# Semaphore waits thinned in the four-layer graph-network kernel: mask loads, the shared output buffer, and the first fill and tanh of each trip

A Trainium2 kernel in raw Bass, reviewed for correctness before it was run.

## The reference

~~~python
import numpy as np
import jax
import jax.numpy as jnp
def _softmax(x, axis=-1):
    return jax.nn.softmax(x, axis=axis)
def _gelu(x):
    return jax.nn.gelu(x, approximate=True)
def _silu(x):
    return jax.nn.silu(x)
def _sigmoid(x):
    return jax.nn.sigmoid(x)
def _layernorm(x, axis=-1, eps=1e-05):
    m = jnp.mean(x, axis=axis, keepdims=True)
    v = jnp.var(x, axis=axis, keepdims=True)
    return (x - m) / jnp.sqrt(v + eps)
def _scatter_add(tgt, idx, src, axis=0):
    return tgt.at[idx].add(src)
def _segment_sum(src, seg, n):
    return jax.ops.segment_sum(src, seg, n)
kernel_name = 'mk_adj_resnorm_d4_adj_r2_f11c4b'
def setup_inputs(seed: int=0):
    np.random.seed(seed)
    _w = jnp.asarray
    def _rec_inputs():
        import jax
        import jax.numpy as jnp
        _gk = jax.random.key(seed)
        x = -0.003407 + 1.001 * jax.random.normal(jax.random.fold_in(_gk, 1), (8, 1024, 64), jnp.float32)
        _w = (1.0 + jnp.arange(1024, dtype=jnp.float32)) ** (-0.5)
        _w = _w / _w.mean()
        _pij = jnp.clip(0.00390625 * _w[:, None] * _w[None, :], 0.0, 1.0)
        _a = jax.random.uniform(jax.random.fold_in(_gk, 2), (8, 1024, 1024)) < _pij
        _a = jnp.logical_or(_a, jnp.swapaxes(_a, -1, -2))
        _a = jnp.logical_or(_a, jnp.eye(1024, dtype=bool))
        _af = _a.astype(jnp.float32)
        _af = _af * jax.random.uniform(jax.random.fold_in(_gk, 3), (8, 1024, 1024), jnp.float32, 0.05, 0.999994)
        adj = _af
        _nm = jnp.ones((8, 1024), dtype=bool)
        nodemask = jnp.where(_nm, 1.0, 0.0).astype(jnp.float32)
        return (x, adj, nodemask)
    x, adj, nodemask = _rec_inputs()
    def _L0_gnn_setup():
        import jax, jax.numpy as jnp
        import numpy as np
        B, N, H = (4, 256, 64)
        key = jax.random.key(seed)
        ks = jax.random.split(key, 11)
        s = 0.05
        return {'t': jnp.float32(0.5), 'h': jax.random.normal(ks[0], (B, N, H), dtype=jnp.float32), 'adjacency': jax.random.uniform(ks[1], (B, N, N), dtype=jnp.float32), 'W1': jax.random.normal(ks[2], (2 * H, H), dtype=jnp.float32) * s, 'b1': jax.random.normal(ks[3], (H,), dtype=jnp.float32) * s, 'W2': jax.random.normal(ks[4], (H, H), dtype=jnp.float32) * s, 'b2': jax.random.normal(ks[5], (H,), dtype=jnp.float32) * s, 'E1': jax.random.normal(ks[6], (2 * H, H), dtype=jnp.float32) * s, 'be1': jax.random.normal(ks[7], (H,), dtype=jnp.float32) * s, 'E2': jax.random.normal(ks[8], (H, 1), dtype=jnp.float32) * s, 'be2': jax.random.normal(ks[9], (1,), dtype=jnp.float32) * s}
    _L0_gnn_all = _L0_gnn_setup()
    _L0_gnn_in = {k: v for k, v in _L0_gnn_all.items() if k in ('t', 'W1', 'b1', 'W2', 'b2', 'E1', 'be1', 'E2', 'be2')}
    del _L0_gnn_all
    def _L1_gnn_setup():
        import jax, jax.numpy as jnp
        import numpy as np
        key = jax.random.key(seed)
        k1, k2, k3, k4 = jax.random.split(key, 4)
        B, N, F_in, F_out = (8, 2048, 64, 64)
        stdv = 1.0 / np.sqrt(F_out)
        inputs = jax.random.normal(k1, (B, N, F_in), dtype=jnp.float32)
        adj = jax.random.uniform(k2, (B, N, N), dtype=jnp.float32)
        weight = jax.random.uniform(k3, (F_in, F_out), minval=-stdv, maxval=stdv, dtype=jnp.float32)
        bias = jax.random.uniform(k4, (F_out,), minval=-stdv, maxval=stdv, dtype=jnp.float32)
        return {'input': inputs, 'adj': adj, 'weight': weight, 'bias': bias}
    _L1_gnn_all = _L1_gnn_setup()
    _L1_gnn_in = {k: v for k, v in _L1_gnn_all.items() if k in ('weight', 'bias')}
    del _L1_gnn_all
    def _L2_gnn_setup():
        import jax, jax.numpy as jnp
        import numpy as np
        NUM_LAYERS = 3
        IN_DIM, HID, LAT = (64, 128, 32)
        B, N = (32, 512)
        NORM_FACTOR = 1.0
        key = jax.random.key(seed)
        ks = jax.random.split(key, 8)
        x = jax.random.normal(ks[0], (B, N, IN_DIM), dtype=jnp.float32)
        adj = jax.random.uniform(ks[1], (B, N, N), dtype=jnp.float32)
        node_mask = jnp.ones((B, N, 1), dtype=jnp.float32)
        s_in = 1.0 / np.sqrt(IN_DIM)
        s_h = 1.0 / np.sqrt(HID)
        W_embed = jax.random.uniform(ks[2], (IN_DIM, HID), jnp.float32, -s_in, s_in)
        Wl = jax.random.uniform(ks[3], (NUM_LAYERS, HID, HID), jnp.float32, -s_h, s_h)
        bl = jax.random.uniform(ks[4], (NUM_LAYERS, HID), jnp.float32, -s_h, s_h)
        W_proj = jax.random.uniform(ks[5], (HID, 2 * LAT), jnp.float32, -s_h, s_h)
        b_proj = jax.random.uniform(ks[6], (2 * LAT,), jnp.float32, -s_h, s_h)
        return {'node_features': x, 'adjacency_matrix': adj, 'node_mask': node_mask, 'W_embed': W_embed, 'Wl': Wl, 'bl': bl, 'W_proj': W_proj, 'b_proj': b_proj}
    _L2_gnn_all = _L2_gnn_setup()
    _L2_gnn_in = {k: v for k, v in _L2_gnn_all.items() if k in ('W_embed', 'Wl', 'bl', 'W_proj', 'b_proj')}
    del _L2_gnn_all
    def _L3_gnn_setup():
        import jax, jax.numpy as jnp
        import numpy as np
        NORM = 1.0
        def _glorot(key, shape):
            fan_in, fan_out = shape
            lim = float(np.sqrt(6.0 / (fan_in + fan_out)))
            return jax.random.uniform(key, shape, jnp.float32, -lim, lim)
        def _gcn_layer(h, adj, W, b):
            msg = h @ W + b
            agg = jnp.einsum('bij,bjd->bid', adj, msg) / NORM
            return jax.nn.relu(agg)
        key = jax.random.key(seed)
        ks = jax.random.split(key, 12)
        B, N = (8, 1024)
        latent, hidden, out_dim = (64, 128, 64)
        inp = {'latent_features': jax.random.normal(ks[0], (B, N, latent), jnp.float32), 'adjacency_matrix': jax.random.uniform(ks[1], (B, N, N), jnp.float32), 'node_mask': jnp.ones((B, N, 1), jnp.float32), 'W0': _glorot(ks[2], (latent, hidden)), 'b0': jnp.zeros((hidden,), jnp.float32), 'W1': _glorot(ks[3], (hidden, hidden)), 'b1': jnp.zeros((hidden,), jnp.float32), 'W2': _glorot(ks[4], (hidden, hidden)), 'b2': jnp.zeros((hidden,), jnp.float32), 'Wout': _glorot(ks[5], (hidden, out_dim)), 'bout': jnp.zeros((out_dim,), jnp.float32)}
        return inp
    _L3_gnn_all = _L3_gnn_setup()
    _L3_gnn_in = {k: v for k, v in _L3_gnn_all.items() if k in ('W0', 'b0', 'W1', 'b1', 'W2', 'b2', 'Wout', 'bout')}
    del _L3_gnn_all
    return {'x': x, 'adj': adj, 'nodemask': nodemask, 'L0_gnn_t': _L0_gnn_in['t'], 'L0_gnn_W1': _L0_gnn_in['W1'], 'L0_gnn_b1': _L0_gnn_in['b1'], 'L0_gnn_W2': _L0_gnn_in['W2'], 'L0_gnn_b2': _L0_gnn_in['b2'], 'L0_gnn_E1': _L0_gnn_in['E1'], 'L0_gnn_be1': _L0_gnn_in['be1'], 'L0_gnn_E2': _L0_gnn_in['E2'], 'L0_gnn_be2': _L0_gnn_in['be2'], 'L1_gnn_weight': _L1_gnn_in['weight'], 'L1_gnn_bias': _L1_gnn_in['bias'], 'L2_gnn_W_embed': _L2_gnn_in['W_embed'], 'L2_gnn_Wl': _L2_gnn_in['Wl'], 'L2_gnn_bl': _L2_gnn_in['bl'], 'L2_gnn_W_proj': _L2_gnn_in['W_proj'], 'L2_gnn_b_proj': _L2_gnn_in['b_proj'], 'L3_gnn_W0': _L3_gnn_in['W0'], 'L3_gnn_b0': _L3_gnn_in['b0'], 'L3_gnn_W1': _L3_gnn_in['W1'], 'L3_gnn_b1': _L3_gnn_in['b1'], 'L3_gnn_W2': _L3_gnn_in['W2'], 'L3_gnn_b2': _L3_gnn_in['b2'], 'L3_gnn_Wout': _L3_gnn_in['Wout'], 'L3_gnn_bout': _L3_gnn_in['bout']}
def reference(x, adj, nodemask, L0_gnn_t, L0_gnn_W1, L0_gnn_b1, L0_gnn_W2, L0_gnn_b2, L0_gnn_E1, L0_gnn_be1, L0_gnn_E2, L0_gnn_be2, L1_gnn_weight, L1_gnn_bias, L2_gnn_W_embed, L2_gnn_Wl, L2_gnn_bl, L2_gnn_W_proj, L2_gnn_b_proj, L3_gnn_W0, L3_gnn_b0, L3_gnn_W1, L3_gnn_b1, L3_gnn_W2, L3_gnn_b2, L3_gnn_Wout, L3_gnn_bout):
    import jax
    import jax.numpy as jnp
    def _L0_gnn_ref(t, h, adjacency, W1, b1, W2, b2, E1, be1, E2, be2):
        import jax, jax.numpy as jnp
        import numpy as np
        B, N, H = (4, 256, 64)
        messages = jnp.einsum('bij,bjh->bih', adjacency, h)
        node_in = jnp.concatenate([h, messages], axis=-1)
        dh = jnp.tanh(node_in @ W1 + b1) @ W2 + b2
        hd = h.shape[-1]
        pi = h @ E1[:hd]
        pj = h @ E1[hd:]
        eh = jnp.tanh(pi[:, :, None, :] + pj[:, None, :, :] + be1)
        edge_updates = (eh @ E2)[..., 0] + be2[0]
        _ = adjacency + edge_updates
        return dh
    def _L1_gnn_ref(input, adj, weight, bias):
        import jax, jax.numpy as jnp
        import numpy as np
        support = jnp.einsum('bni,io->bno', input, weight)
        out = jnp.einsum('bnm,bmo->bno', adj, support)
        return out + bias
    def _L2_gnn_ref(node_features, adjacency_matrix, node_mask, W_embed, Wl, bl, W_proj, b_proj):
        import jax, jax.numpy as jnp
        import numpy as np
        NUM_LAYERS = 3
        IN_DIM, HID, LAT = (64, 128, 32)
        B, N = (32, 512)
        NORM_FACTOR = 1.0
        h = jnp.einsum('bni,ih->bnh', node_features, W_embed)
        for i in range(NUM_LAYERS):
            msg = jnp.einsum('bnh,hk->bnk', h, Wl[i]) + bl[i]
            agg = jnp.einsum('bnm,bmk->bnk', adjacency_matrix, msg) / NORM_FACTOR
            h = jax.nn.relu(agg)
        mean_logvar = jnp.einsum('bnh,hk->bnk', h, W_proj) + b_proj
        return mean_logvar * node_mask
    def _L3_gnn_ref(latent_features, adjacency_matrix, node_mask, W0, b0, W1, b1, W2, b2, Wout, bout):
        import jax, jax.numpy as jnp
        import numpy as np
        NORM = 1.0
        def _glorot(key, shape):
            fan_in, fan_out = shape
            lim = float(np.sqrt(6.0 / (fan_in + fan_out)))
            return jax.random.uniform(key, shape, jnp.float32, -lim, lim)
        def _gcn_layer(h, adj, W, b):
            msg = h @ W + b
            agg = jnp.einsum('bij,bjd->bid', adj, msg) / NORM
            return jax.nn.relu(agg)
        h = _gcn_layer(latent_features, adjacency_matrix, W0, b0)
        h = _gcn_layer(h, adjacency_matrix, W1, b1)
        h = _gcn_layer(h, adjacency_matrix, W2, b2)
        return (h @ Wout + bout) * node_mask
    x = _layernorm(x + _L0_gnn_ref(L0_gnn_t, x, adj, L0_gnn_W1, L0_gnn_b1, L0_gnn_W2, L0_gnn_b2, L0_gnn_E1, L0_gnn_be1, L0_gnn_E2, L0_gnn_be2), axis=-1)
    x = _layernorm(x + _L1_gnn_ref(x, adj, L1_gnn_weight, L1_gnn_bias), axis=-1)
    x = _layernorm(x + _L2_gnn_ref(x, adj, nodemask[..., None], L2_gnn_W_embed, L2_gnn_Wl, L2_gnn_bl, L2_gnn_W_proj, L2_gnn_b_proj), axis=-1)
    x = _layernorm(x + _L3_gnn_ref(x, adj, nodemask[..., None], L3_gnn_W0, L3_gnn_b0, L3_gnn_W1, L3_gnn_b1, L3_gnn_W2, L3_gnn_b2, L3_gnn_Wout, L3_gnn_bout), axis=-1)
    return x
_drawn_inputs = setup_inputs
def setup_inputs(seed=0):
    import zlib
    import numpy as np
    out = dict(_drawn_inputs(seed))
    spreads = {'L3_gnn_b0': (0.0, 0.1),
     'L3_gnn_b1': (0.0, 0.1),
     'L3_gnn_b2': (0.0, 0.8),
     'L3_gnn_bout': (0.0, 0.8)}
    factors = {}
    for name, (base, spread) in spreads.items():
        noise = np.random.default_rng([zlib.crc32(name.encode()), seed]).standard_normal(out[name].shape)
        drawn = base * np.exp(spread * noise) if base else spread * noise
        out[name] = jnp.asarray(drawn.astype(out[name].dtype))
    for name, factor in factors.items():
        out[name] = (out[name] * factor).astype(out[name].dtype)
    return out
~~~

## The kernel before

This version passed the check below.

~~~python
from contextlib import ExitStack
import numpy as np
import concourse.bass as bass
from concourse import mybir
P = 128
B, N, D, HID = 8, 1024, 64, 128
CH = N // P
HALF = N // 2
HC = CH // 2
PAIRS = B // 2
SLOTS = CH // 2
EPS = 1e-5
F32 = mybir.dt.float32
F32R = mybir.dt.float32r
ALU = mybir.AluOpType
ACT = mybir.ActivationFunctionType
AX_X = mybir.AxisListType.X
WIDE = ["ones", "ident", "w1b", "w1a", "enc1", "enc2", "dec0", "dec1", "dec2"]
NARROW = ["w2", "gcn", "proj", "dout"]
COL = {n: i * P for i, n in enumerate(WIDE)}
COL |= {n: len(WIDE) * P + i * D for i, n in enumerate(NARROW)}
N_SPLIT = len(WIDE) * P + len(NARROW) * D
COL["enc0"] = N_SPLIT
N_W = N_SPLIT + P
COL["embedT"], COL["enc0w"] = N_SPLIT, N_SPLIT + P
N_STAGE = N_SPLIT + 2 * P
N_EXACT = 2 * P
BCOL = {"enc1": 0, "enc2": 128, "dec1": 256, "dec2": 384, "w2": 512, "gcn": 576, "proj": 640, "dout": 704,
        "tanh": 768, "enc0": 769, "dec0": 770}
N_BIAS = 771
FIRST_AT, SECOND_AT, XT_AT = 7, 22, 26
LN_OF = {0: 0, 1: 1, 4: 2, 7: 3}
LIFT_OF = {2: 0, 5: 1}
MSG_OF = {2: 0, 3: 1, 5: 2, 6: 3}
LIFT_W = {2: "enc0", 5: "dec0"}
MSG_W = {2: "enc1", 3: "enc2", 5: "dec1", 6: "dec2"}
NODE_W = {1: "gcn", 4: "proj", 7: "dout"}
NARROW_K = (0, 1, 2, 5)
ORDER = [(k, s) for k in range(8) for s in range(2)]
FILLS = []
for _k, _s in ORDER:
    FILLS.append((_k, _s, "agg"))
    if _k == 1:
        FILLS.append((_k, _s, "rowsum"))
    if _k in LIFT_OF:
        FILLS.append((_k, _s, "lift"))
def graph_networks(nc: bass.Bass, x, adj_t, mask, weights, biases, out):
    with ExitStack() as ctx:
        def sb(name, shape, dt=F32):
            return ctx.enter_context(nc.sbuf_tensor(name, shape, dt))
        def sem(name):
            return ctx.enter_context(nc.semaphore(name))
        def sems(name, n):
            return [sem(f"{name}{i}") for i in range(n)]
        a_hi = [sb(f"a_hi{s}", [P, CH, N], F32R) for s in range(2)]
        a_lo = [sb(f"a_lo{s}", [P, CH, N], F32R) for s in range(2)]
        raw = sb("raw", [P, CH, N])
        stat = [sb(f"stat{s}", [P, CH, 2 * HID], F32R) for s in range(2)]
        feat_hi = sb("feat_hi", [P, N], F32R)
        feat_lo = sb("feat_lo", [P, N], F32R)
        stacked = sb("stacked", [P, N], F32R)
        rows = [sb(f"rows{s}", [P, N]) for s in range(2)]
        work = sb("work", [P, N])
        xn = [sb(f"xn{s}", [P, CH, D]) for s in range(2)]
        x_in = sb("x_in", [P, CH, D])
        spare = sb("spare", [P, CH, D])
        mk = [sb(f"mk{s}", [P, CH]) for s in range(2)]
        w_hi = sb("w_hi", [P, N_W], F32R)
        w_lo = sb("w_lo", [P, N_W - N_EXACT], F32R)
        bias = sb("bias", [P, N_BIAS])
        ln_s = sb("ln_s", [P, CH])
        ln_q = sb("ln_q", [P, CH])
        ln_d = sb("ln_d", [P, CH])
        ln_r = sb("ln_r", [P, CH])
        eps = sb("eps", [P, 1])
        stage_w = raw[:, CH - 2:CH, :].rearrange("p c n -> p (c n)")
        y = work[:, 0:HALF].rearrange("p (c d) -> p c d", d=D)
        sq = work[:, HALF:N].rearrange("p (c d) -> p c d", d=D)
        agg = [ctx.enter_context(nc.psum_tensor(f"agg{s}", [P, N], F32)) for s in range(2)]
        den = [ctx.enter_context(nc.psum_tensor(f"den{s}", [P, N], F32)) for s in range(2)]
        w_loaded = sem("w_loaded")
        w_rounded = sem("w_rounded")
        w_product = sem("w_product")
        w_ready = sem("w_ready")
        bias_loaded = sem("bias_loaded")
        x_loaded = sem("x_loaded")
        mask_loaded = sems("mask_loaded", 2)
        raw_loaded = sems("raw_loaded", SLOTS)
        out_stored = sem("out_stored")
        a_freed = sems("a_freed", 2)
        a_hi_ready = sems("a_hi_ready", SLOTS)
        a_lo_ready = sems("a_lo_ready", SLOTS)
        rows_added = sem("rows_added")
        bias_masked = sem("bias_masked")
        xb_ready = sems("xb_ready", 2)
        agg_done = sems("agg_done", 2)
        xt_done = sems("xt_done", 2)
        pre_done = sems("pre_done", 2)
        node_done = sems("node_done", 2)
        rows_done = sems("rows_done", 2)
        lift_done = sems("lift_done", 2)
        msg_done = sems("msg_done", 2)
        xt_ready = sems("xt_ready", 2)
        tanh_done = sems("tanh_done", 2)
        tanh_rounded = sems("tanh_rounded", 2)
        tanh_split = sems("tanh_split", 2)
        feat_hi_ready = sem("feat_hi_ready")
        feat_lo_ready = sem("feat_lo_ready")
        rows_ready = sems("rows_ready", 2)
        lifted = sems("lifted", 2)
        msg_biased = sems("msg_biased", 2)
        stat_hi_ready = sems("stat_hi_ready", 2)
        stat_ready = sems("stat_ready", 2)
        y_masked = sem("y_masked")
        y_done = sems("y_done", 2)
        ln_sum = sem("ln_sum")
        ln_centered = sem("ln_centered")
        ln_squared = sem("ln_squared")
        ln_sqsum = sem("ln_sqsum")
        ln_std = sem("ln_std")
        ln_rstd = sem("ln_rstd")
        ln_scaled = sem("ln_scaled")
        def wait(eng, semaphore, value):
            if not (isinstance(value, int) and value == 0):
                eng.wait_ge(semaphore, value)
        def batch(s, u):
            return u * 2 + s
        def n_agg(k, h, u):
            return u * 16 + (2 * k + h + 1)
        def n_stat(k, h, u):
            return u * 16 + (2 * k + h + 1)
        def n_node(k, u):
            return u * 4 + (LN_OF[k] + 1)
        def n_half(h, u):
            return u * 2 + (h + 1)
        def n_lift(k, h, u):
            return u * 4 + (2 * LIFT_OF[k] + h + 1)
        def n_msg(k, h, u):
            return u * 8 + (2 * MSG_OF[k] + h + 1)
        def n_ln(k, s, u):
            return u * 8 + (2 * LN_OF[k] + s + 1)
        def n_fill(k, s, kind, h, u):
            return u * (2 * len(FILLS)) + (2 * FILLS.index((k, s, kind)) + h + 1)
        def cols(h):
            return slice(h * HALF, (h + 1) * HALF)
        def per_node(a):
            return a.unsqueeze(2).to_broadcast([P, CH, D])
        def per_feature(name):
            return bias[:, BCOL[name]:BCOL[name] + D].unsqueeze(1).to_broadcast([P, CH, D])
        def stat_hi(s, k, h):
            return stat[s][:, h * HC:(h + 1) * HC, 0:D if k in NARROW_K else HID]
        def stat_lo(s, k, h):
            w = D if k in NARROW_K else HID
            return stat[s][:, h * HC:(h + 1) * HC, w:2 * w]
        def half_of(a, h):
            return a[:, h * HC:(h + 1) * HC, :]
        def feat_read(eng, k, s, kind, h, u):
            if kind == "rowsum":
                wait(eng, rows_done[s], n_half(h, u))
            elif kind == "lift":
                wait(eng, msg_done[s], n_msg(k, h, u))
            elif k == 0:
                wait(eng, pre_done[s], n_half(h, u))
            elif k in LIFT_OF:
                wait(eng, lift_done[s], n_lift(k, h, u))
            elif k in MSG_OF:
                wait(eng, msg_done[s], n_msg(k, h, u))
            else:
                wait(eng, node_done[s], n_node(k, u))
        block = ctx.enter_context(nc.Block())
        @block.sync
        def _(sp):
            def load_raw(s, u, first=False):
                b = batch(s, u)
                if not first:
                    wait(sp, a_lo_ready[0], b)
                for j in range(SLOTS):
                    if not first:
                        wait(sp, rows_added, (b - 1) * (CH - 1) + (2 * j + 1))
                        if j > 0:
                            wait(sp, a_lo_ready[j], b)
                    elif j == SLOTS - 1:
                        sp.wait_ge(w_ready, 1)
                    sp.dma_start(raw[:, 2 * j:2 * j + 2, :], adj_t[b, :, 2 * j:2 * j + 2, :]).then_inc(raw_loaded[j], 16)
            def load_x(s, u, last_s=None, last_u=None):
                if last_s is not None:
                    wait(sp, xb_ready[last_s], last_u * 4 + 1)
                    wait(sp, stat_ready[last_s], n_stat(0, 1, last_u))
                sp.dma_start(x_in[:], x[batch(s, u)]).then_inc(x_loaded, 16)
            def load_mask(s, u):
                wait(sp, y_done[s], u * 4)
                sp.dma_start(mk[s][:], mask[batch(s, u)]).then_inc(mask_loaded[s], 16)
            def store(s, u):
                wait(sp, ln_scaled, n_ln(7, s, u))
                sp.dma_start(out[batch(s, u)], spare[:]).then_inc(out_stored, 16)
            sp.dma_start(stage_w[:, 0:N_STAGE], weights).then_inc(w_loaded, 16)
            load_x(0, 0)
            sp.dma_start(bias[:], biases).then_inc(bias_loaded, 16)
            load_raw(0, 0, first=True)
            load_mask(0, 0)
            load_mask(1, 0)
            load_x(1, 0, 0, 0)
            load_raw(1, 0)
            def pair(u, more):
                if more:
                    load_raw(0, u + 1)
                    load_x(0, u + 1, 1, u)
                store(0, u)
                if more:
                    load_mask(0, u + 1)
                    load_raw(1, u + 1)
                    load_x(1, u + 1, 0, u + 1)
                store(1, u)
                if more:
                    load_mask(1, u + 1)
            with sp.Fori(0, PAIRS - 1) as u:
                pair(u, True)
            pair(PAIRS - 1, False)
            sp.wait_ge(out_stored, 16 * B)
        @block.gpsimd
        def _(pool):
            def add_rows(s, u, j):
                b = batch(s, u)
                wait(pool, raw_loaded[j], (b + 1) * 16)
                at = b * (CH - 1) + 2 * j
                if j == 0:
                    wait(pool, lifted[s], u * 4)
                    nc.gpsimd.tensor_tensor(rows[s][:], raw[:, 0], raw[:, 1], ALU.add).then_inc(rows_added, 1)
                    return
                for c in range(2):
                    wait(pool, rows_added, at - 1 + c)
                    nc.gpsimd.tensor_tensor(rows[s][:], rows[s][:], raw[:, 2 * j + c], ALU.add).then_inc(rows_added, 1)
            def take_batch(s, u):
                j = SLOTS - 1
                for i in range(j):
                    add_rows(s, u, i)
                wait(pool, a_hi_ready[j], batch(s, u) + 1)
                nc.gpsimd.tensor_tensor(a_lo[s][:, 2 * j:2 * j + 2], raw[:, 2 * j:2 * j + 2],
                                        a_hi[s][:, 2 * j:2 * j + 2].bitcast(F32), ALU.subtract).then_inc(a_lo_ready[j], 1)
                add_rows(s, u, j)
            def residual0(s, u):
                wait(pool, x_loaded, (batch(s, u) + 1) * 16)
                wait(pool, y_done[s], u * 4)
                nc.gpsimd.tensor_tensor(xn[s][:], x_in[:], per_feature("w2"), ALU.add).then_inc(xb_ready[s], 1)
            def residual(s, u, k):
                if k > 0:
                    n = u * 4 + (2 * (LN_OF[k] - 1) + s + 1)
                    wait(pool, mask_loaded[s], (u + 1) * 16)
                    wait(pool, out_stored, u * 32)
                    wait(pool, xb_ready[1 - s], n_node(k, u) + s)
                    nc.gpsimd.tensor_tensor(spare[:], per_node(mk[s][:]), per_feature("proj" if k == 1 else "dout"),
                                            ALU.mult).then_inc(bias_masked, 1)
                    pool.wait_ge(bias_masked, n)
                wait(pool, stat_ready[s], n_stat(k + 1, 1, u))
                term = per_feature("gcn") if k == 0 else spare[:]
                nc.gpsimd.tensor_tensor(xn[s][:], xn[s][:], term, ALU.add).then_inc(xb_ready[s], 1)
            pool.wait_ge(bias_loaded, 16)
            residual0(0, 0)
            take_batch(0, 0)
            residual0(1, 0)
            take_batch(1, 0)
            def pair(u, more):
                for k in (0, 1, 4):
                    for s in range(2):
                        residual(s, u, k)
                if more:
                    for s in range(2):
                        take_batch(s, u + 1)
                        residual0(s, u + 1)
            with pool.Fori(0, PAIRS - 1) as u:
                pair(u, True)
            pair(PAIRS - 1, False)
        @block.scalar
        def _(act):
            def split_adj(s, u, freed):
                b = batch(s, u)
                for j in range(SLOTS):
                    wait(act, raw_loaded[j], (b + 1) * 16)
                    if freed is not None:
                        if j < SLOTS - 1:
                            wait(act, a_freed[s], freed * (SLOTS - 1) + (j + 1))
                        else:
                            wait(act, agg_done[s], n_agg(7, 1, freed))
                    nc.scalar.activation(a_hi[s][:, 2 * j:2 * j + 2], raw[:, 2 * j:2 * j + 2], ACT.Copy).then_inc(a_hi_ready[j], 1)
            def round_x(s, u, last):
                wait(act, x_loaded, (batch(s, u) + 1) * 16)
                if last is not None:
                    wait(act, agg_done[s], n_agg(7, 1, last))
                for h in range(2):
                    nc.scalar.activation(stat_hi(s, 0, h), half_of(x_in, h), ACT.Copy).then_inc(stat_hi_ready[s], 1)
            def fill(k, s, kind, u):
                at = FILLS.index((k, s, kind))
                for h in range(2):
                    if at:
                        feat_read(act, *FILLS[at - 1], h, u)
                    else:
                        wait(act, node_done[1], u * 4)
                    if kind == "agg":
                        wait(act, agg_done[s], n_agg(k, h, u))
                        source, fn = agg[s][:, cols(h)], (ACT.Copy if k in NARROW_K else ACT.Relu)
                    elif kind == "lift":
                        wait(act, lifted[s], n_lift(k, h, u))
                        source, fn = work[:, cols(h)], ACT.Relu
                    else:
                        wait(act, rows_added, (batch(s, u) + 1) * (CH - 1))
                        source, fn = rows[s][:, cols(h)], ACT.Copy
                    nc.scalar.activation(feat_hi[:, cols(h)], source, fn).then_inc(feat_hi_ready, 1)
            def norm(k, s, u):
                i = n_ln(k, s, u)
                wait(act, ln_centered, i)
                nc.scalar.activation(sq, y, ACT.Square).then_inc(ln_squared, 1)
                wait(act, ln_sqsum, i)
                nc.scalar.activation(ln_d[:], ln_q[:], ACT.Sqrt, bias=eps[:, 0:1], scale=1.0 / D).then_inc(ln_std, 1)
                if k < 7:
                    wait(act, ln_scaled, i)
                    for h in range(2):
                        nc.scalar.activation(stat_hi(s, k + 1, h), half_of(xn[s], h), ACT.Copy).then_inc(stat_hi_ready[s], 1)
            def round_msg(k, s, u):
                for h in range(2):
                    wait(act, msg_biased[s], n_msg(k, h, u))
                    nc.scalar.activation(stat_hi(s, k + 1, h), work[:, cols(h)].rearrange("p (c n) -> p c n", n=HID),
                                         ACT.Copy).then_inc(stat_hi_ready[s], 1)
            def finish(k, s, u):
                if k == 0:
                    wait(act, node_done[1 - s], (u * 4) if s == 0 else n_node(0, u))
                    wait(act, xt_done[s], u + 1)
                    nc.scalar.activation(stacked[:], den[s][:], ACT.Copy).then_inc(xt_ready[s], 1)
                fill(k, s, "agg", u)
                if k == 0:
                    wait(act, ln_scaled, u * 8 + s)
                    for h in range(2):
                        wait(act, pre_done[s], n_half(h, u))
                        nc.scalar.activation(work[:, cols(h)], den[s][:, cols(h)], ACT.Tanh,
                                             bias=bias[:, BCOL["tanh"]:BCOL["tanh"] + 1]).then_inc(tanh_done[s], 1)
                if k == 1:
                    fill(k, s, "rowsum", u)
                    for h in range(2):
                        wait(act, rows_done[s], n_half(h, u))
                        nc.scalar.activation(rows[s][:, cols(h)], agg[s][:, cols(h)], ACT.Copy).then_inc(rows_ready[s], 1)
                if k in LIFT_OF:
                    fill(k, s, "lift", u)
                if k in MSG_OF:
                    round_msg(k, s, u)
                if k in LN_OF:
                    norm(k, s, u)
            act.wait_ge(w_rounded, 1)
            round_x(0, 0, None)
            split_adj(0, 0, None)
            act.wait_ge(bias_loaded, 16)
            round_x(1, 0, None)
            split_adj(1, 0, None)
            def pair(u, more):
                for k, s in ORDER:
                    finish(k, s, u)
                    if more and k == 7:
                        round_x(s, u + 1, u)
                        split_adj(s, u + 1, u)
            with act.Fori(0, PAIRS - 1) as u:
                pair(u, True)
            pair(PAIRS - 1, False)
        @block.vector
        def _(dve):
            def split_adj(s, u):
                b = batch(s, u)
                for j in range(SLOTS - 1):
                    wait(dve, a_hi_ready[j], b + 1)
                    nc.vector.tensor_tensor(a_lo[s][:, 2 * j:2 * j + 2], raw[:, 2 * j:2 * j + 2],
                                            a_hi[s][:, 2 * j:2 * j + 2].bitcast(F32), ALU.subtract).then_inc(a_lo_ready[j], 1)
            def split_stat(s, u, k, source):
                for h in range(2):
                    wait(dve, stat_hi_ready[s], n_stat(k, h, u))
                    nc.vector.tensor_tensor(stat_lo(s, k, h), source(h), stat_hi(s, k, h).bitcast(F32),
                                            ALU.subtract).then_inc(stat_ready[s], 1)
            def fill(k, s, kind, u):
                for h in range(2):
                    wait(dve, feat_hi_ready, n_fill(k, s, kind, h, u))
                    hi, lo = feat_hi[:, cols(h)].bitcast(F32), feat_lo[:, cols(h)]
                    if kind == "agg" and k not in NARROW_K:
                        ins = nc.vector.scalar_tensor_tensor(out=lo, in0=agg[s][:, cols(h)], scalar=0.0, in1=hi,
                                                             op0=ALU.max, op1=ALU.subtract)
                    elif kind == "lift":
                        ins = nc.vector.scalar_tensor_tensor(out=lo, in0=work[:, cols(h)], scalar=0.0, in1=hi,
                                                             op0=ALU.max, op1=ALU.subtract)
                    else:
                        source = agg[s] if kind == "agg" else rows[s]
                        ins = nc.vector.tensor_tensor(lo, source[:, cols(h)], hi, ALU.subtract)
                    ins.then_inc(feat_lo_ready, 1)
            def add_row_bias(k, s, u):
                for h in range(2):
                    if k == 2:
                        wait(dve, rows_ready[s], n_half(h, u))
                    wait(dve, lift_done[s], n_lift(k, h, u))
                    b = BCOL[LIFT_W[k]]
                    nc.vector.scalar_tensor_tensor(out=work[:, cols(h)], in0=rows[s][:, cols(h)], scalar=bias[:, b:b + 1],
                                                   in1=den[s][:, cols(h)], op0=ALU.mult, op1=ALU.add).then_inc(lifted[s], 1)
            def add_msg_bias(k, s, u):
                source = agg[s] if k in LIFT_OF else den[s]
                b = BCOL[MSG_W[k]]
                b_all = bias[:, b:b + HID].unsqueeze(1).to_broadcast([P, HC, HID])
                for h in range(2):
                    wait(dve, msg_done[s], n_msg(k, h, u))
                    nc.vector.tensor_tensor(work[:, cols(h)].rearrange("p (c n) -> p c n", n=HID),
                                            source[:, cols(h)].rearrange("p (c n) -> p c n", n=HID),
                                            b_all, ALU.add).then_inc(msg_biased[s], 1)
                split_stat(s, u, k + 1, lambda h: work[:, cols(h)].rearrange("p (c n) -> p c n", n=HID))
            def norm(k, s, u):
                i = n_ln(k, s, u)
                source = (agg if k == 0 else den)[s][:, 0:HALF].rearrange("p (c d) -> p c d", d=D)
                wait(dve, node_done[s], n_node(k, u))
                if k < 4:
                    wait(dve, xb_ready[s], n_node(k, u))
                    nc.vector.tensor_tensor(y, source, xn[s][:], ALU.add).then_inc(y_done[s], 1)
                else:
                    wait(dve, mask_loaded[s], (u + 1) * 16)
                    nc.vector.tensor_tensor(y, source, per_node(mk[s][:]), ALU.mult).then_inc(y_masked, 1)
                    wait(dve, y_masked, u * 4 + (2 * (LN_OF[k] - 2) + s + 1))
                    wait(dve, xb_ready[s], n_node(k, u))
                    nc.vector.tensor_tensor(y, y, xn[s][:], ALU.add).then_inc(y_done[s], 1)
                wait(dve, y_done[s], n_node(k, u))
                nc.vector.tensor_reduce(ln_s[:], y, AX_X, ALU.add).then_inc(ln_sum, 1)
                wait(dve, ln_sum, i)
                nc.vector.scalar_tensor_tensor(out=y, in0=per_node(ln_s[:]), scalar=-1.0 / D, in1=y,
                                               op0=ALU.mult, op1=ALU.add).then_inc(ln_centered, 1)
                wait(dve, ln_squared, i)
                nc.vector.tensor_reduce(ln_q[:], sq, AX_X, ALU.add).then_inc(ln_sqsum, 1)
                wait(dve, ln_std, i)
                nc.vector.reciprocal(ln_r[:], ln_d[:]).then_inc(ln_rstd, 1)
                wait(dve, ln_rstd, i)
                if k < 7:
                    nc.vector.tensor_tensor(xn[s][:], y, per_node(ln_r[:]), ALU.mult).then_inc(ln_scaled, 1)
                    wait(dve, ln_scaled, i)
                    split_stat(s, u, k + 1, lambda h: half_of(xn[s], h))
                else:
                    wait(dve, out_stored, batch(s, u) * 16)
                    for r in range(2):
                        wait(dve, xb_ready[r], n_node(7, u))
                    nc.vector.tensor_tensor(spare[:], y, per_node(ln_r[:]), ALU.mult).then_inc(ln_scaled, 1)
            def finish(k, s, u):
                fill(k, s, "agg", u)
                if k == 0:
                    for h in range(2):
                        wait(dve, tanh_done[s], n_half(h, u))
                        nc.vector.tensor_copy(stacked[:, cols(h)], work[:, cols(h)]).then_inc(tanh_rounded[s], 1)
                    for h in range(2):
                        wait(dve, tanh_rounded[s], n_half(h, u))
                        nc.vector.tensor_tensor(stacked[D:P, cols(h)], work[D:P, cols(h)],
                                                stacked[D:P, cols(h)].bitcast(F32), ALU.subtract).then_inc(tanh_split[s], 1)
                if k == 1:
                    fill(k, s, "rowsum", u)
                if k in LIFT_OF:
                    add_row_bias(k, s, u)
                    fill(k, s, "lift", u)
                if k in MSG_OF:
                    add_msg_bias(k, s, u)
                if k in LN_OF:
                    norm(k, s, u)
            nc.vector.memset(eps[:], EPS)
            dve.wait_ge(w_loaded, 16)
            nc.vector.tensor_copy(w_hi[:, 0:N_SPLIT], stage_w[:, 0:N_SPLIT]).then_inc(w_rounded, 1)
            dve.wait_ge(w_rounded, 1)
            nc.vector.tensor_tensor(w_lo[:, 0:N_SPLIT - N_EXACT], stage_w[:, N_EXACT:N_SPLIT],
                                    w_hi[:, N_EXACT:N_SPLIT].bitcast(F32), ALU.subtract)
            dve.wait_ge(w_product, 1)
            nc.vector.tensor_copy(w_hi[:, N_SPLIT:N_W], den[0][:, 0:P]).then_inc(w_rounded, 1)
            dve.wait_ge(w_rounded, 2)
            nc.vector.tensor_tensor(w_lo[:, N_SPLIT - N_EXACT:N_W - N_EXACT], den[0][:, 0:P], w_hi[:, N_SPLIT:N_W].bitcast(F32),
                                    ALU.subtract).then_inc(w_ready, 1)
            dve.wait_ge(x_loaded, 16)
            split_stat(0, 0, 0, lambda h: half_of(x_in, h))
            split_adj(0, 0)
            dve.wait_ge(x_loaded, 32)
            split_stat(1, 0, 0, lambda h: half_of(x_in, h))
            split_adj(1, 0)
            def pair(u, more):
                for k, s in ORDER:
                    finish(k, s, u)
                    if more and k == 7:
                        split_stat(s, u + 1, 0, lambda h: half_of(x_in, h))
                        split_adj(s, u + 1)
            with dve.Fori(0, PAIRS - 1) as u:
                pair(u, True)
            pair(PAIRS - 1, False)
        @block.tensor
        def _(pe):
            def w(part, name, width=P):
                at = COL[name] - (N_EXACT if part is w_lo else 0)
                return part[:, at:at + width]
            def feature_layer(target, terms, h, done):
                for i, (wt, src) in enumerate(terms):
                    ins = nc.tensor.matmul(target[:, cols(h)], wt, src[:, cols(h)], start=(i == 0), stop=(i == len(terms) - 1))
                ins.then_inc(done, 1)
            def node_layer(target, name, width, h, done=None):
                for c in range(h * HC, (h + 1) * HC):
                    at = slice(c * P, (c + 1) * P)
                    for i, (a, b) in enumerate([(feat_hi, w_hi), (feat_lo, w_hi), (feat_hi, w_lo)]):
                        ins = nc.tensor.matmul(target[:, c * width:(c + 1) * width], a[:, at], w(b, name, width),
                                               start=(i == 0), stop=(i == 2))
                if done is not None:
                    ins.then_inc(done, 1)
            def first_dense(k, s, u):
                def filled(h):
                    wait(pe, feat_lo_ready, n_fill(k, s, "agg", h, u))
                if k == 0:
                    wait(pe, xt_ready[s], u + 1)
                    for h in range(2):
                        filled(h)
                        feature_layer(den[s], [(w(w_hi, "w1b"), feat_hi), (w(w_hi, "w1b"), feat_lo), (w(w_lo, "w1b"), feat_hi),
                                               (w(w_hi, "w1a"), stacked), (w(w_lo, "w1a"), stacked)], h, pre_done[s])
                elif k in LIFT_OF:
                    n = LIFT_W[k]
                    for h in range(2):
                        filled(h)
                        feature_layer(den[s], [(w(w_hi, n), feat_hi), (w(w_hi, n), feat_lo), (w(w_lo, n), feat_hi)], h, lift_done[s])
                elif k in MSG_OF:
                    for h in range(2):
                        filled(h)
                        node_layer(den[s], MSG_W[k], HID, h, msg_done[s])
                else:
                    for h in range(2):
                        filled(h)
                        node_layer(den[s], NODE_W[k], D, h, node_done[s] if h else None)
            def second_dense(k, s, u):
                if k == 0:
                    for h in range(2):
                        wait(pe, tanh_split[s], n_half(h, u))
                        for c in range(h * HC, (h + 1) * HC):
                            for i, part in enumerate((w_hi, w_lo)):
                                ins = nc.tensor.matmul(agg[s][:, c * D:(c + 1) * D], stacked[:, c * P:(c + 1) * P],
                                                       w(part, "w2", D), start=(i == 0), stop=(i == 1))
                    ins.then_inc(node_done[s], 1)
                elif k == 1:
                    for h in range(2):
                        wait(pe, feat_lo_ready, n_fill(k, s, "rowsum", h, u))
                        feature_layer(agg[s], [(w(w_hi, "ones"), feat_hi), (w(w_hi, "ones"), feat_lo)], h, rows_done[s])
                elif k in LIFT_OF:
                    for h in range(2):
                        wait(pe, feat_lo_ready, n_fill(k, s, "lift", h, u))
                        node_layer(agg[s], MSG_W[k], HID, h, msg_done[s])
            def transpose_x(s, u):
                wait(pe, y_done[s], u * 4)
                for c in range(CH):
                    ins = nc.tensor.matmul(den[s][:, c * P:(c + 1) * P], stat[s][:, c, 0:P], w(w_hi, "ident"), start=True, stop=True)
                ins.then_inc(xt_done[s], 1)
            def aggregate(k, s, u, start, stop):
                if k in NARROW_K:
                    terms = [(a_hi, slice(0, P)), (a_lo, slice(0, P))]
                else:
                    terms = [(a_hi, slice(0, P)), (a_hi, slice(P, 2 * P)), (a_lo, slice(0, P))]
                last = len(terms) - 1
                if k == 0:
                    steps = [(c, i, h) for c in range(CH) for i in range(len(terms)) for h in range(2)]
                else:
                    steps = [(c, i, h) for h in range(2) for c in range(CH) for i in range(len(terms))]
                for n, (c, i, h) in list(enumerate(steps))[start:stop]:
                    if n == 0 or (c == HC and i == 0 and h == 0):
                        wait(pe, stat_ready[s], n_stat(k, c // HC, u))
                    if k == 2 and c == 0 and i == 0:
                        wait(pe, rows_ready[s], n_half(h, u))
                    if k == 0 and c % 2 == 0 and i == 0 and h == 0:
                        wait(pe, a_lo_ready[c // 2], batch(s, u) + 1)
                    src, at = terms[i]
                    ins = nc.tensor.matmul(agg[s][:, cols(h)], stat[s][:, c, at], src[s][:, c, cols(h)],
                                           start=(c == 0 and i == 0), stop=(c == CH - 1 and i == last))
                    if c == CH - 1 and i == last:
                        ins.then_inc(agg_done[s], 1)
                    elif k == 7 and h == 1 and c % 2 == 1 and i == last:
                        ins.then_inc(a_freed[s], 1)
            def stage(k, s, u, k0, s0, u0):
                aggregate(k, s, u, 0, FIRST_AT)
                first_dense(k0, s0, u0)
                aggregate(k, s, u, FIRST_AT, SECOND_AT)
                second_dense(k0, s0, u0)
                aggregate(k, s, u, SECOND_AT, XT_AT)
                if k == 0:
                    transpose_x(s, u)
                aggregate(k, s, u, XT_AT, None)
            pe.wait_ge(w_loaded, 16)
            nc.tensor.matmul(den[0][:, 0:P], stage_w[:, COL["embedT"]:COL["embedT"] + P],
                             stage_w[:, COL["enc0w"]:COL["enc0w"] + P], start=True, stop=True).then_inc(w_product, 1)
            pe.wait_ge(w_ready, 1)
            aggregate(0, 0, 0, 0, XT_AT)
            transpose_x(0, 0)
            aggregate(0, 0, 0, XT_AT, None)
            def pair(u, more):
                for (k0, s0), (k, s) in zip(ORDER, ORDER[1:]):
                    stage(k, s, u, k0, s0, u)
                if more:
                    stage(0, 0, u + 1, 7, 1, u)
                else:
                    first_dense(7, 1, u)
            with pe.Fori(0, PAIRS - 1) as u:
                pair(u, True)
            pair(PAIRS - 1, False)
def kernel(**inputs):
    import concourse.bacc as bacc
    from concourse.bass_utils import run_bass_kernel_spmd
    a = {k: np.asarray(v) for k, v in inputs.items()}
    def nodes(v):
        return np.ascontiguousarray(v.reshape(B, CH, P, -1).transpose(0, 2, 1, 3))
    def twice(v):
        return np.concatenate([v, v], axis=0)
    w1 = a["L0_gnn_W1"]
    parts = {
        "ones": np.ones((P, P), np.float32), "ident": np.eye(P, dtype=np.float32),
        "w1b": np.tile(w1[D:], (2, 2)), "w1a": np.tile(w1[:D], (2, 2)),
        "enc1": a["L2_gnn_Wl"][1], "enc2": a["L2_gnn_Wl"][2],
        "dec0": twice(a["L3_gnn_W0"]), "dec1": a["L3_gnn_W1"], "dec2": a["L3_gnn_W2"],
        "w2": twice(a["L0_gnn_W2"]), "gcn": twice(a["L1_gnn_weight"]),
        "proj": a["L2_gnn_W_proj"], "dout": a["L3_gnn_Wout"],
    }
    embed = a["L2_gnn_W_embed"].T
    weights = np.concatenate([parts[n] for n in WIDE + NARROW] + [embed, embed, a["L2_gnn_Wl"][0]], axis=1)
    along = [a["L2_gnn_bl"][1], a["L2_gnn_bl"][2], a["L3_gnn_b1"], a["L3_gnn_b2"],
             a["L0_gnn_b2"], a["L1_gnn_bias"], a["L2_gnn_b_proj"], a["L3_gnn_bout"]]
    down = [np.tile(a["L0_gnn_b1"], 2), a["L2_gnn_bl"][0], a["L3_gnn_b0"]]
    biases = np.concatenate([np.tile(np.concatenate(along), (P, 1)), np.stack(down, axis=1)], axis=1)
    arrays = {
        "x": nodes(a["x"]),
        "adj_t": nodes(a["adj"].transpose(0, 2, 1)),
        "mask": np.ascontiguousarray(a["nodemask"].reshape(B, CH, P).transpose(0, 2, 1)),
        "weights": np.ascontiguousarray(weights),
        "biases": np.ascontiguousarray(biases),
    }
    nc = bacc.Bacc("TRN2", target_bir_lowering=False, num_devices=1, dynamic_dma_scratch_size=1024)
    aps = {n: nc.dram_tensor(n, v.shape, mybir.dt.from_np(v.dtype), kind="ExternalInput").ap() for n, v in arrays.items()}
    out = nc.dram_tensor("out", (B, P, CH, D), F32, kind="ExternalOutput").ap()
    graph_networks(nc, aps["x"], aps["adj_t"], aps["mask"], aps["weights"], aps["biases"], out)
    r = run_bass_kernel_spmd(nc, [arrays], core_ids=[0])
    return np.ascontiguousarray(r.results[0]["out"].transpose(0, 2, 1, 3)).reshape(B, N, D)
~~~

## The change

The kernel runs four graph networks with residual layernorms over pairs of batches, with hand-placed semaphores between the five engine streams. This revision removes waits that other orderings already imply and routes the reuse of `spare` through the mask loads. `load_mask` now waits for the matching output store, so `mask_loaded` also tells Pool and the vector engine that the earlier stores have landed. The scalar engine drops waits on `node_done[1]` and `ln_scaled` that matmul order and its own earlier waits already cover.

~~~diff
--- before.py
+++ after.py
@@ -187,9 +187,10 @@
                     wait(sp, xb_ready[last_s], last_u * 4 + 1)
                     wait(sp, stat_ready[last_s], n_stat(0, 1, last_u))
                 sp.dma_start(x_in[:], x[batch(s, u)]).then_inc(x_loaded, 16)
             def load_mask(s, u):
-                wait(sp, y_done[s], u * 4)
+                if not (isinstance(u, int) and u == 0):
+                    wait(sp, out_stored, (batch(s, u) - 1) * 16)
                 sp.dma_start(mk[s][:], mask[batch(s, u)]).then_inc(mask_loaded[s], 16)
             def store(s, u):
                 wait(sp, ln_scaled, n_ln(7, s, u))
                 sp.dma_start(out[batch(s, u)], spare[:]).then_inc(out_stored, 16)
@@ -244,10 +245,10 @@
                 nc.gpsimd.tensor_tensor(xn[s][:], x_in[:], per_feature("w2"), ALU.add).then_inc(xb_ready[s], 1)
             def residual(s, u, k):
                 if k > 0:
                     n = u * 4 + (2 * (LN_OF[k] - 1) + s + 1)
-                    wait(pool, mask_loaded[s], (u + 1) * 16)
-                    wait(pool, out_stored, u * 32)
+                    for r in range(2):
+                        wait(pool, mask_loaded[r], (u + 1) * 16)
                     wait(pool, xb_ready[1 - s], n_node(k, u) + s)
                     nc.gpsimd.tensor_tensor(spare[:], per_node(mk[s][:]), per_feature("proj" if k == 1 else "dout"),
                                             ALU.mult).then_inc(bias_masked, 1)
                     pool.wait_ge(bias_masked, n)
@@ -292,10 +293,8 @@
                 at = FILLS.index((k, s, kind))
                 for h in range(2):
                     if at:
                         feat_read(act, *FILLS[at - 1], h, u)
-                    else:
-                        wait(act, node_done[1], u * 4)
                     if kind == "agg":
                         wait(act, agg_done[s], n_agg(k, h, u))
                         source, fn = agg[s][:, cols(h)], (ACT.Copy if k in NARROW_K else ACT.Relu)
                     elif kind == "lift":
@@ -321,14 +320,14 @@
                     nc.scalar.activation(stat_hi(s, k + 1, h), work[:, cols(h)].rearrange("p (c n) -> p c n", n=HID),
                                          ACT.Copy).then_inc(stat_hi_ready[s], 1)
             def finish(k, s, u):
                 if k == 0:
-                    wait(act, node_done[1 - s], (u * 4) if s == 0 else n_node(0, u))
+                    if s == 1:
+                        wait(act, node_done[0], n_node(0, u))
                     wait(act, xt_done[s], u + 1)
                     nc.scalar.activation(stacked[:], den[s][:], ACT.Copy).then_inc(xt_ready[s], 1)
                 fill(k, s, "agg", u)
                 if k == 0:
-                    wait(act, ln_scaled, u * 8 + s)
                     for h in range(2):
                         wait(act, pre_done[s], n_half(h, u))
                         nc.scalar.activation(work[:, cols(h)], den[s][:, cols(h)], ACT.Tanh,
                                              bias=bias[:, BCOL["tanh"]:BCOL["tanh"] + 1]).then_inc(tanh_done[s], 1)
@@ -430,9 +429,12 @@
                     nc.vector.tensor_tensor(xn[s][:], y, per_node(ln_r[:]), ALU.mult).then_inc(ln_scaled, 1)
                     wait(dve, ln_scaled, i)
                     split_stat(s, u, k + 1, lambda h: half_of(xn[s], h))
                 else:
-                    wait(dve, out_stored, batch(s, u) * 16)
+                    if s == 0:
+                        wait(dve, mask_loaded[1], (u + 1) * 16)
+                    else:
+                        wait(dve, out_stored, batch(0, u) * 16 + 16)
                     for r in range(2):
                         wait(dve, xb_ready[r], n_node(7, u))
                     nc.vector.tensor_tensor(spare[:], y, per_node(ln_r[:]), ALU.mult).then_inc(ln_scaled, 1)
             def finish(k, s, u):
~~~

## The check

The check is the build for the chip, then a run in the instruction-level simulator with its race detector on. The run must end, and the outputs must be finite and agree with the reference within bounds. The ways it can end:

A. it passes
B. a data race: two accesses to the same memory (SBUF, PSUM or DRAM) that nothing orders, a PSUM bank conflict among them
C. a semaphore race: a wait that different increments can meet, or an increment or clear that is not ordered with a wait and can change what the wait sees
D. deadlock or hang: instructions wait on each other for ever, whether the build finds the cycle, the simulator stops, or the run times out
E. NaN or inf turns up in an output or on the way
F. wrong values: finite, but they differ from the reference by more than the check allows
G. a read of memory that was never written or still holds another tile's data, or an access out of bounds
H. the build refuses the kernel: no space, an operand or instruction that the hardware rules do not allow, or a check of the builder such as low-precision accumulation
I. the chip stops the program with an error

## The review, before the run

Nothing changes in shapes, layouts, PSUM use or arithmetic. Only ordering is at stake, so each removed wait needs a replacement path.

**`mk[s]` rewritten by DMA.** `load_mask(0, u+1)` waits `out_stored >= (2u+1)*16`, which is store(0,u). `load_mask(1, u+1)` waits `(2u+2)*16`, which is store(1,u). SP issued each store only after `ln_scaled` reached `n_ln(7,s,u)`. That follows the vector engine's k=7 read of `mk[s]`, and it follows Pool's read through `xb_ready`. This is later than the old `y_done` wait. At u=0 both forms wait for nothing.

**`spare`, Pool write at k=1.** The earlier user is store(1,u-1).
- The old guard was `out_stored >= 32u`.
- The new guard is `mask_loaded[1] >= (u+1)*16`. Its DMA is issued after SP waits `out_stored >= (2u+1-1)*16 = 32u`, the same condition one DMA later.
- Waiting for both `r` matters, because `mask_loaded[0]` alone would prove only store(0,u-1). The loop covers both.

**`spare`, vector write at k=7.**
- s=0 takes the same `mask_loaded[1]` path.
- s=1 waits `batch(0,u)*16+16 = (2u+1)*16`, the same number as before.
- Pool's uses are still closed by `wait(dve, xb_ready[r], n_node(7, u))`.

**`feat_hi`, first fill of a trip.** The last reader is `first_dense(7,1,u-1)`. PE runs it inside `stage(0,0,u,7,1,u-1)` at step 7. `agg_done[0]` for k=0 comes from steps 30 and 31 of 32. PE completes in order, so waiting on `agg_done` covers it. The vector engine's read of `feat_hi` precedes `feat_lo_ready`, which that dense layer waited on.

**`stacked`, s=0.** The last reader is `second_dense(0,1,u-1)`, far ahead of `transpose_x(0,u)` in PE order. `xt_done[0] >= u+1` therefore implies it. The vector writes are covered by `tanh_split[1]`. The s=1 wait is kept.

**`work`, overwritten by tanh (least obvious place).**
- s=1 needs `ln_scaled >= 8u+1`. The scalar engine already waited for exactly that in `norm(0,0,u)`, where `k < 7`.
- s=0 needs the vector read of `y` in `norm(7,1,u-1)`, and the k=7 norm on the scalar engine does not wait `ln_scaled`. The path is `pre_done[0]`, then PE's wait on `feat_lo_ready`, then the vector fill (0,0). That fill follows `norm(7,1,u-1)` in vector program order. The passing version already relies on a later vector completion covering an earlier one: the first `w_lo` subtract carries no increment.

**Semaphore races.** Two stores are never in flight together. store(1,u) needs `ln_scaled`, which follows the vector wait on store(0,u). Each mask load follows waits on its predecessor. Pool's new wait on `mask_loaded[0]` in `residual(1,u,4)` precedes the next increment, since store(0,u) needs `xb_ready[1] = 4u+4`. All counts rise monotonically and `out_stored` ends at 128.

**Deadlock.** SP's extra wait after `store(0,u)` depends only on a DMA already issued. `load_mask(1,u)` ends SP's trip u-1, right after the store Pool previously waited on. Nothing earlier in SP depends on `residual(·,u,1)`. For u=0 both masks are issued before `load_x(1,0)`.

**Build.** `(batch(s, u) - 1) * 16` uses symbolic arithmetic already present in `load_raw`. Its smallest looped value is 16.

The place that deserves least trust is ordering that passes through SP's wait and a mask DMA to protect `spare`. It is sound if the race detector lets a DMA inherit its issuer's order, as the Trainium skill's "DMA: Bandwidth & Descriptors" supports: semaphore waits happen on the issuing sequencer before dispatch.

Chances: A 92%, B 4%, C 1.5%, D 1%, E 0.2%, F 0.5%, G 0.2%, H 0.5%, I 0.1%.

Forecast: A

## The result

The version passed the check.

## Which parts matter

Each of these was run through the same check:

- the change without its part at lines 191 to 191 (from `wait(sp, y_done[s], u * 4)`) of the kernel before: passed the check
- the change without its part at lines 248 to 249 (from `wait(pool, mask_loaded[s], (u + 1) * 16)`) of the kernel before: passed the check
- the change without its part at lines 434 to 434 (from `wait(dve, out_stored, batch(s, u) * 16)`) of the kernel before: passed the check

## Why

The version passed, and so did three variants that each put one part of the old code back. The safety of each place below is read from the code. The runs show only that the check accepts the whole and these three variants.

**`spare`, written by Pool at k=1.** The earlier user is the DMA of `store(1, u-1)`, which reads `spare`.
- The new path is `wait(sp, out_stored, (batch(s, u) - 1) * 16)`. For s=1 this is 32u, then the mask DMA, then Pool's `wait(pool, mask_loaded[r], (u + 1) * 16)` for both `r`.
- For s=0 the value is (2u-1)*16, which proves only `store(0, u-1)`. A Pool wait on `mask_loaded[s]` alone would leave `residual(0, u, 1)` without proof that `store(1, u-1)` had finished. That slip was not run.

**What the left-out parts show.**
- Restoring Pool's old waits passed. Its `wait(pool, out_stored, u * 32)` proves the store directly.
- Restoring the vector engine's old wait passed. For s=1 it is the same number, (2u+1)*16. For s=0 it is 32u, which the mask path already implies.
- Restoring `wait(sp, y_done[s], u * 4)` also passed. In that variant no engine waits for `out_stored` to reach 32u before Pool's write. What remains is that `load_mask(1, u)` follows `store(1, u-1)` on SP's queue. The check therefore does not depend on the new wait in `load_mask`. The result does not show whether the detector credits queue order or misses the pair.

**`mk[s]`.** The new SP wait covers `store(0, u)` for s=0 and `store(1, u)` for s=1, when loading the next trip's mask. Each store was issued after `ln_scaled` reached `n_ln(7, s, u)`, which follows the last vector read of `mk[s]`. Pool's read is covered by `xb_ready`.

**`feat_hi`, first fill of a trip.** The last reader, `first_dense(7, 1, u-1)`, runs in trip u-1's `stage(0, 0, u + 1, 7, 1, u)` after steps 0 to 6 (`FIRST_AT` is 7). For k=0 `agg_done[0]` is raised by steps 30 and 31 of 32. The scalar engine's `wait(act, agg_done[s], n_agg(k, h, u))` therefore follows that read, since PE runs in order. If that dense layer came after step 31, `agg_done` would no longer prove it (not run).

**`stacked`, s=0.** Its last PE reader, `second_dense(0, 1, u-1)`, comes before `transpose_x(0, u)` in PE order, so `wait(act, xt_done[s], u + 1)` follows it; the vector writes are behind `tanh_split[1]`, which that reader waited on. For s=1 the wait on `node_done[0]` was kept.

**`work`, overwritten by tanh.**
- For s=1 the removed value was 8u+1. The scalar engine had already waited for it in `norm(0, 0, u)`, at `wait(act, ln_scaled, i)`.
- For s=0 the path is `pre_done[0]`, PE's wait on `feat_lo_ready`, and the vector fill (0,0), which follows `norm(7, 1, u-1)` in program order. It needs a later vector completion to cover an earlier one.

**Counts and cycles.** `store(1, u)` needs `ln_scaled`, which follows the vector wait for `store(0, u)`, so the two stores do not overlap on `out_stored`. In SP's order `load_mask(1, u)` comes after `store(1, u-1)`, and nothing before it waits for a Pool step of `residual(·, u, 1)`. No cycle forms.

**Not settled.** The three removed waits on the scalar engine were not put back one at a time. The runs bear on them only in that the whole change and the three variants, all without these waits, pass.

## On a chip

The simulator does not settle the s=0 tanh path on a chip: it needs a later vector instruction's semaphore to mean that an earlier one has finished reading `work`. The Trainium skill's "VectorE: DVE Perf Modes" warns that the pipeline drain is no data-visibility fence, but it measures a read after a write; here the tanh overwrites bytes that an earlier instruction reads, a case that page does not measure. For `spare`, this version waits for the full `out_stored` count, which the skill's "DMA: Bandwidth & Descriptors" names as the ordering an author has; no chip run is shown.

## The review in hindsight

The forecast was right. The step that decided it was treating each removed wait as needing its own replacement and working it out with numbers: 32u through `mask_loaded[1]`, steps 30 and 31 against `FIRST_AT`, and 8u+1 already awaited in `norm(0,0,u)`. It also saw that the loop over both `r` was needed, because `mask_loaded[0]` proves only `store(0,u-1)`.

It put least trust in a chain through SP's wait and a mask DMA, on the condition that the detector lets a DMA inherit its issuer's order. The variant without the new SP wait also passed, so the pass does not confirm that condition: `load_mask(1, u)` already stands behind `store(1, u-1)` in SP's stream, and that may have been enough. The review noted this order under Deadlock but did not treat it as a second possible path. It does not affect the forecast.

## What to carry to other kernels

When a wait is removed, write down the last user of the buffer, the remaining wait that follows it and the number that wait must reach; check each stream separately, as s=0 and s=1 here prove different stores. When one DMA's completion is made to vouch for another's, have the issuer wait for the first DMA's full count before issuing the second. If the check also passes with such a wait left out, as it did here, the check is not evidence that the wait does the work.
